# A change to a kernel

A Trainium2 kernel in raw Bass. Each change is traced through the code before it is run; then its result is given, and at the end why.

## The kernel

This version passes the check below.

~~~python
from contextlib import ExitStack
import concourse.bass as bass
from concourse import mybir
F32 = mybir.dt.float32
F32R = mybir.dt.float32r
I32 = mybir.dt.int32
ALU = mybir.AluOpType
ACT = mybir.ActivationFunctionType
AX = mybir.AxisListType
P = 128
SLOTS = 32
ONEHOT = [10, 11, 16, 17, 18]
GROUPS = [[(0, 4)], [(4, 4)], [(12, 4)], [(19, 4)], [(23, 4)], [(8, 2)]]
def features(group):
    return [f + k for f, n in group for k in range(n)]
def plan_steps(T, NU, NOH, NG, ND):
    steps = []
    for n in range(NOH):
        steps.append(("hot", 0, n))
        if 1 <= n <= NG:
            steps.append(("group", 0, n - 1))
    steps += [("group", 0, g) for g in range(NOH - 1, NG)]
    later = [("hot", 1, n) for n in range(NOH)]
    for t in range(T):
        chains = [c for c in ((t - 1,) if t <= ND else ()) if c >= 0] + ([t] if t >= ND else [])
        groups = [("group", t + 1, g) for g in range(NG)] if t + 1 < T else []
        for u in range(NU):
            steps.append(("gram", t, u))
            if t == 0 and u == 1:
                steps.append(later.pop(0))
        for c in chains:
            steps += groups[:1] + [("l1", c)] + groups[1:2] + [("h1", c)] + groups[2:3] + [("l2", c)]
            groups = groups[3:]
        while groups or later:
            steps += [later.pop(0)] if later else []
            steps += groups[:1]
            groups = groups[1:]
    return steps
def dlrm_tower(nc, dense, ids, tables, w1, b1, w2, b2, w3, out):
    B, D = dense.shape
    NF = len(tables) + 1
    N1, N2 = w2.shape
    T = B // P
    HT = T // 2
    HB = HT * P
    NCOL = NF - 1
    NQ = (NCOL + 3) // 4
    GB = 4
    UG = 8
    UB = GB * UG
    NU = P // UB
    GC = GB * NCOL
    BK = 512
    NOH = len(ONEHOT)
    R8 = 8
    RP = tables[ONEHOT[0] - 1].shape[0] // R8
    NG = len(GROUPS)
    NPAIR = NF * (NF - 1) // 2
    ACT_ONLY = 1
    ND = 2
    ACT_CHUNKS = (2, 4, 7)
    OHB = 16
    RAW = 2
    gathered = [f for g in GROUPS for f in features(g) if f]
    assert D == P and N1 == BK and sorted(gathered + ONEHOT) == list(range(1, NF))
    assert all(tables[f - 1].shape[0] == R8 * RP for f in ONEHOT) and w1.shape[0] == 2 * D + NPAIR
    steps = plan_steps(T, NU, NOH, NG, ND)
    banked = [s for s in steps if s[0] in ("hot", "group", "h1")]
    def bank_of(s):
        return banked.index(s) % 2
    def stored_by_act(s):
        return s[0] != "group" or s[1] == 1 or s[2] % 2 == 1
    def stored_count(s):
        return sum(stored_by_act(b) == stored_by_act(s) for b in banked[:banked.index(s) + 1])
    def pair_row(i):
        return D + i * NF - i * (i + 1) // 2
    def pair_runs():
        for i in range(NCOL):
            n, j = pair_row(i) - D, i + 1
            while j < NF:
                k = min(NF - j, P - n % P)
                yield i, j, k, n // P, n % P
                n, j = n + k, j + k
    PACKS = len(list(pair_runs()))
    NK = NPAIR // P + 1
    KR = NPAIR - (NK - 1) * P
    assert 64 <= KR < 96
    def act_stores(t, q):
        return q >= (0, 2, 2, 2)[t]
    def act_builds(h, c):
        return h == 0 and c in ACT_CHUNKS
    def chunks_built(h, n, c, on_act):
        return sum(act_builds(a, k) == on_act
                   for a in range(h + 1) for m in range(NOH if a < h else n + 1)
                   for k in range(R8 if (a, m) != (h, n) else c + 1))
    def next_hot(s):
        m = s[1] * NOH + s[2] + 1
        return (m // NOH, m % NOH) if m < 2 * NOH else None
    def chunk_no(h, n, c):
        return (h * NOH + n) * R8 + c
    with ExitStack() as ctx:
        def sb(name, shape, dt=F32):
            return ctx.enter_context(nc.sbuf_tensor(name, shape, dt))
        def sem(name):
            return ctx.enter_context(nc.semaphore(name))
        ids_i = sb("ids_i", [P, T, NF - 1], I32)
        ids_f = sb("ids_f", [P, T, NF - 1])
        ids_t = sb("ids_t", [NF - 1, B], F32R)
        x_rows = sb("x_rows", [P, T, D])
        rows = sb("rows", [P, 2, len(gathered), D])
        emb_t = sb("emb_t", [P, T, P, SLOTS])
        z = sb("z", [P, 2, NQ, P])
        w_pair = sb("w_pair", [P, NQ, N1])
        zd = sb("zd", [P, 2, NK, P])
        w_d = sb("w_d", [P, NK, N1])
        w_x = sb("w_x", [P, N1])
        w_2 = sb("w_2", [P, N1 // P, N2])
        w_3 = sb("w_3", [P, N2])
        b_2 = sb("b_2", [1, N2])
        ones = sb("ones", [1, P])
        zeros = sb("zeros", [P, 1])
        ident = sb("ident", [P, P])
        ident_r = sb("ident_r", [NF - 1, NF - 1], F32R)
        row_i = sb("row_i", [P, R8], I32)
        row_no = sb("row_no", [P, R8])
        neg_row = sb("neg_row", [P, R8])
        tab = sb("tab", [P, RAW, R8, D])
        tab_hi = sb("tab_hi", [P, NOH, R8, D], F32R)
        tab_lo = sb("tab_lo", [P, NOH, R8, D], F32R)
        hot = sb("hot", [P, OHB, HB], F32R)
        away = sb("away", [P, 2, HB])
        h1 = sb("h1", [P, N1])
        w_xb = h1
        h1_t = sb("h1_t", [P, N1 // P, P])
        h2w = sb("h2w", [P, N2])
        y = sb("y", [P, T])
        ps = ctx.enter_context(nc.psum_tensor("ps", [P, 8, BK], F32))
        ROT, GRAM, H = 0, 2, 6
        IDV, IDA = (2, 6), 4
        ids_in = sem("ids_in")
        x_in = sem("x_in")
        tab_in = [sem(f"tab_in{n}") for n in range(NOH)]
        w_pair_in = sem("w_pair_in")
        w_d_in = sem("w_d_in")
        zd_in = [sem(f"zd_in{t}") for t in range(ND)]
        w_x_in = sem("w_x_in")
        w_2_in = sem("w_2_in")
        small_in = sem("small_in")
        rows_in = [[sem(f"rows_in{t}_{g}") for g in range(NG)] for t in range(T)]
        y_out = sem("y_out")
        zeros_ready = sem("zeros_ready")
        w_pair_zeroed = sem("w_pair_zeroed")
        ident_zeroed = sem("ident_zeroed")
        ident_ready = sem("ident_ready")
        row_i_ready = sem("row_i_ready")
        row_no_ready = sem("row_no_ready")
        pads_ready = sem("pads_ready")
        ids_f_ready = sem("ids_f_ready")
        ids_t_ps = sem("ids_t_ps")
        ids_t_ready = sem("ids_t_ready")
        w_x_ready = sem("w_x_ready")
        ids_bc_dve = sem("ids_bc_dve")
        ids_bc_act = sem("ids_bc_act")
        hi_ready = sem("hi_ready")
        lo_ready = sem("lo_ready")
        hot_dve = sem("hot_dve")
        away_ready = sem("away_ready")
        hot_act = sem("hot_act")
        hot_used = sem("hot_used")
        group_ps = sem("group_ps")
        stored_dve = sem("stored_dve")
        stored_act = sem("stored_act")
        gram_ps = sem("gram_ps")
        z_dve = sem("z_dve")
        z_act = sem("z_act")
        l1_ps = sem("l1_ps")
        h1_ready = sem("h1_ready")
        h1_t_ps = sem("h1_t_ps")
        l2_ps = sem("l2_ps")
        h2w_ready = sem("h2w_ready")
        y_ready = sem("y_ready")
        def wait_stored(eng, s):
            eng.wait_ge(stored_act if stored_by_act(s) else stored_dve, stored_count(s))
        def wait_z(eng, units):
            eng.wait_ge(z_act, units)
            if units > ACT_ONLY * NU:
                eng.wait_ge(z_dve, units - ACT_ONLY * NU)
        def wait_z_free(eng, t):
            if t - 2 < ND:
                eng.wait_ge(zd_in[t - 2], 16 * PACKS)
            else:
                eng.wait_ge(l1_ps, t - 1)
        def z_copies(t, u):
            bank = GRAM + 2 * (u % 2)
            for q in range(GB):
                for r in range(4):
                    nq = len(range(r, NCOL, 4))
                    src = ps[32 * q:32 * q + SLOTS, bank:bank + 2, 0:4 * GC].rearrange(
                        "p k (g c) -> p k g c", g=4)[:, :, :, q * NCOL + r:(q + 1) * NCOL:4]
                    dst = z[32 * r:32 * r + SLOTS, t % 2, 0:nq, u * UB:(u + 1) * UB].rearrange(
                        "p n (k g b) -> p k g b n", k=2, b=GB)[:, :, :, q, :]
                    yield q, src, dst
        def group_copies(s):
            _, t, g = s
            m = 0
            for f0, n in GROUPS[g]:
                yield (emb_t[:, t, :, f0:f0 + n],
                       ps[:, ROT + bank_of(s), m * P:(m + n) * P].rearrange("p (f b) -> p b f", f=n))
                m += n
        block = ctx.enter_context(nc.Block())
        @block.sync
        def _(sp):
            sp.dma_start(ids_i[:], ids.rearrange("(t p) f -> p t f", p=P)).then_inc(ids_in, 16)
            for n, f in enumerate(ONEHOT):
                if n >= RAW:
                    sp.wait_ge(lo_ready, n - RAW + 1)
                sp.dma_start(tab[0:RP, n % RAW], tables[f - 1].rearrange("(p c) d -> p c d", c=R8)).then_inc(tab_in[n], 16)
            sp.dma_start(w_x[:], w1[0:D, :]).then_inc(w_x_in, 16)
            sp.dma_start(w_xb[:], w1[D + NPAIR:, :]).then_inc(w_x_in, 16)
            sp.dma_start(w_d[:, 0:NK - 1, :], w1[D:D + (NK - 1) * P, :].rearrange("(k p) n -> p k n", p=P)).then_inc(w_d_in, 16)
            sp.dma_start(w_d[0:KR, NK - 1, :], w1[D + (NK - 1) * P:D + NPAIR, :]).then_inc(w_d_in, 16)
            sp.dma_start(w_d[KR:KR + 1, NK - 1, :], b1.rearrange("(a n) -> a n", a=1)).then_inc(w_d_in, 16)
            sp.dma_start(w_2[:], w2.rearrange("(c p) n -> p c n", p=P)).then_inc(w_2_in, 16)
            sp.dma_start(b_2[:], b2.rearrange("(a n) -> a n", a=1)).then_inc(small_in, 16)
            sp.dma_start(w_3[:], w3.rearrange("n a -> a n").to_broadcast([P, N2])).then_inc(small_in, 16)
            sp.wait_ge(w_pair_zeroed, 1)
            for i in range(NCOL):
                at = 32 * (i % 4)
                sp.dma_start(w_pair[at + i + 1:at + NF, i // 4, :],
                             w1[pair_row(i):pair_row(i) + NF - 1 - i, :]).then_inc(w_pair_in, 16)
            at = 32 * (NCOL % 4)
            sp.dma_start(w_pair[at:at + 1, NQ - 1, :], b1.rearrange("(a n) -> a n", a=1)).then_inc(w_pair_in, 16)
            sp.wait_ge(pads_ready, 1)
            for t in range(ND):
                wait_z(sp, (t + 1) * NU)
                for i, j, n, k, p in pair_runs():
                    at = 32 * (i % 4) + j
                    sp.dma_start(zd[p:p + n, t % 2, k, :], z[at:at + n, t % 2, i // 4, :]).then_inc(zd_in[t], 16)
            for t in range(T):
                sp.wait_ge(y_ready, t + 1)
                sp.dma_start(out[t * P:(t + 1) * P, :], y[:, t:t + 1]).then_inc(y_out, 16)
            sp.wait_ge(y_out, 16 * T)
        @block.gpsimd
        def _(pool):
            nc.gpsimd.memset(ident[:], 0.0).then_inc(ident_zeroed, 1)
            nc.gpsimd.iota(row_i[:], pattern=[[1, R8]], base=0, channel_multiplier=R8).then_inc(row_i_ready, 1)
            pool.wait_ge(ident_zeroed, 1)
            nc.gpsimd.affine_select(out=ident[:], in_=ident[:], compare_op=ALU.not_equal, fill=1.0, base=0,
                                    pattern=[[-1, P]], channel_multiplier=1).then_inc(ident_ready, 1)
            pool.wait_ge(ids_in, 16)
            for t in range(T):
                if t >= 2:
                    pool.wait_ge(group_ps, (t - 1) * NG)
                for g, group in enumerate(GROUPS):
                    for f in features(group):
                        if f:
                            pool.indirect_dma_start(
                                out=rows[:, t % 2, gathered.index(f), :], out_offset=None, in_=tables[f - 1],
                                in_offset=bass.IndirectOffsetOnAxis(ids_i[:, t, f - 1:f], 0),
                            ).then_inc(rows_in[t][g], 16)
        @block.scalar
        def _(act):
            act.dma_start(x_rows[:], dense.rearrange("(t p) d -> p t d", p=P)).then_inc(x_in, 16)
            act.wait_ge(zeros_ready, 1)
            nc.scalar.copy(w_pair[:].rearrange("p k n -> p (k n)"),
                           zeros[:].to_broadcast([P, NQ * N1])).then_inc(w_pair_zeroed, 1)
            def split_hi(n):
                act.wait_ge(tab_in[n], 16)
                nc.scalar.copy(tab_hi[0:RP, n], tab[0:RP, n % RAW]).then_inc(hi_ready, 1)
            def build_hots(h, n):
                act.wait_ge(ids_bc_act, n + 1)
                def one_hot(c):
                    a = chunks_built(h, n, c, True)
                    act.wait_ge(away_ready, a)
                    k = chunk_no(h, n, c)
                    if k >= OHB:
                        act.wait_ge(hot_used, k - OHB + 1)
                    nc.scalar.activation(hot[0:RP, k % OHB], away[0:RP, a % 2], ACT.Relu, bias=1.0,
                                         scale=-1.0).then_inc(hot_act, 1)
                for m, c in enumerate(ACT_CHUNKS):
                    a = chunks_built(h, n, c, True)
                    if a == 1:
                        act.wait_ge(row_no_ready, 1)
                    if a > 2:
                        act.wait_ge(hot_act, a - 2)
                    nc.scalar.activation(away[0:RP, a % 2], ps[0:RP, IDA + n % 2, 0:HB], ACT.Abs,
                                         bias=neg_row[0:RP, c:c + 1]).then_inc(away_ready, 1)
                    if m:
                        one_hot(ACT_CHUNKS[m - 1])
                one_hot(ACT_CHUNKS[-1])
            def store_hot(s):
                _, h, n = s
                act.wait_ge(hot_used, chunk_no(h, n, R8 - 1) + 1)
                nc.scalar.copy(emb_t[:, h * HT:(h + 1) * HT, :, ONEHOT[n]],
                               ps[:, ROT + bank_of(s), 0:HB].rearrange("p (t b) -> p t b", t=HT)).then_inc(stored_act, 1)
            split_hi(0)
            build_hots(0, 0)
            split_hi(1)
            for s in steps:
                if s[0] == "hot":
                    ahead = next_hot(s)
                    if ahead and ahead[0] == 0:
                        build_hots(*ahead)
                        if ahead[1] + 1 < NOH:
                            split_hi(ahead[1] + 1)
                    store_hot(s)
                if s[0] == "group" and stored_by_act(s):
                    act.wait_ge(group_ps, s[1] * NG + s[2] + 1)
                    copies = list(group_copies(s))
                    for dst, src in copies[:-1]:
                        nc.scalar.copy(dst, src)
                    nc.scalar.copy(*copies[-1]).then_inc(stored_act, 1)
                elif s[0] == "gram":
                    _, t, u = s
                    act.wait_ge(gram_ps, t * NU + u + 1)
                    if u == 0 and t >= 2:
                        wait_z_free(act, t)
                    last = None
                    for q, src, dst in z_copies(t, u):
                        if act_stores(t, q):
                            last = nc.scalar.copy(dst, src)
                    last.then_inc(z_act, 1)
                elif s[0] == "l1":
                    t = s[1]
                    act.wait_ge(l1_ps, t + 1)
                    if t >= 1:
                        act.wait_ge(h1_t_ps, t)
                    nc.scalar.activation(h1[:], ps[:, H, :], ACT.Relu).then_inc(h1_ready, 1)
                elif s[0] == "h1":
                    t = s[1]
                    act.wait_ge(h1_t_ps, t + 1)
                    if t >= 1:
                        act.wait_ge(l2_ps, t)
                    nc.scalar.copy(h1_t[:], ps[:, ROT + bank_of(s), :].rearrange(
                        "p (c b) -> p c b", b=P)).then_inc(stored_act, 1)
        @block.vector
        def _(dve):
            nc.vector.memset(zeros[:], 0.0).then_inc(zeros_ready, 1)
            nc.vector.memset(ones[:], 1.0)
            nc.vector.memset(emb_t[:, 0:HT, :, NF:], 0.0)
            dve.wait_ge(ids_in, 16)
            nc.vector.tensor_copy(ids_f[:], ids_i[:]).then_inc(ids_f_ready, 1)
            dve.wait_ge(ident_ready, 1)
            nc.vector.tensor_copy(ident_r[:], ident[0:NF - 1, 0:NF - 1])
            dve.wait_ge(row_i_ready, 1)
            nc.vector.tensor_scalar(neg_row[:], row_i[:], -1.0, None, ALU.mult)
            nc.vector.tensor_copy(row_no[:], row_i[:]).then_inc(row_no_ready, 1)
            dve.wait_ge(ids_t_ps, 1)
            nc.vector.tensor_copy(ids_t[:], ps[0:NF - 1, IDV[1], :]).then_inc(ids_t_ready, 1)
            dve.wait_ge(row_no_ready, 1)
            def build_hots(h, n):
                dve.wait_ge(ids_bc_dve, h * NOH + n + 1)
                for c in range(R8):
                    if h == 0 and c == 3:
                        dve.wait_ge(hi_ready, n + 1)
                        nc.vector.tensor_tensor(tab_lo[0:RP, n], tab[0:RP, n % RAW], tab_hi[0:RP, n].bitcast(F32),
                                                ALU.subtract).then_inc(lo_ready, 1)
                    if not act_builds(h, c):
                        k = chunk_no(h, n, c)
                        if k >= OHB:
                            dve.wait_ge(hot_used, k - OHB + 1)
                        nc.vector.tensor_scalar(hot[0:RP, k % OHB], ps[0:RP, IDV[h] + n % 2, 0:HB], row_no[0:RP, c:c + 1],
                                                None, ALU.is_equal).then_inc(hot_dve, 1)
            build_hots(0, 0)
            nc.vector.memset(emb_t[:, HT:, :, NF:], 0.0)
            at = 32 * (NCOL % 4)
            nc.vector.memset(z[at:at + 1, :, NQ - 1, :], 1.0)
            nc.vector.memset(zd[64:KR + 1, :, NK - 1, :], 1.0).then_inc(pads_ready, 1)
            for s in steps:
                if s[0] == "hot":
                    if next_hot(s):
                        build_hots(*next_hot(s))
                elif s[0] == "group" and not stored_by_act(s):
                    dve.wait_ge(group_ps, s[1] * NG + s[2] + 1)
                    copies = list(group_copies(s))
                    for dst, src in copies[:-1]:
                        nc.vector.tensor_copy(dst, src)
                    nc.vector.tensor_copy(*copies[-1]).then_inc(stored_dve, 1)
                elif s[0] == "gram":
                    _, t, u = s
                    if (t, u) == (0, 0):
                        dve.wait_ge(w_x_in, 32)
                        nc.vector.tensor_tensor(w_x[:], w_x[:], w_xb[:], ALU.add).then_inc(w_x_ready, 1)
                    if t < ACT_ONLY:
                        continue
                    dve.wait_ge(gram_ps, t * NU + u + 1)
                    if u == 0 and t >= 2:
                        wait_z_free(dve, t)
                    mine = [(dst, src) for q, src, dst in z_copies(t, u) if not act_stores(t, q)]
                    for dst, src in mine[:-1]:
                        nc.vector.tensor_copy(dst, src)
                    nc.vector.tensor_copy(*mine[-1]).then_inc(z_dve, 1)
                elif s[0] == "l2":
                    t = s[1]
                    dve.wait_ge(l2_ps, t + 1)
                    if t == 0:
                        dve.wait_ge(small_in, 32)
                    if t >= 1:
                        dve.wait_ge(y_ready, t)
                    nc.vector.scalar_tensor_tensor(out=h2w[:], in0=ps[:, H, 0:N2], scalar=0.0, in1=w_3[:],
                                                   op0=ALU.max, op1=ALU.mult).then_inc(h2w_ready, 1)
                    dve.wait_ge(h2w_ready, t + 1)
                    nc.vector.tensor_reduce(out=y[:, t:t + 1], in_=h2w[:], axis=AX.X, op=ALU.add).then_inc(y_ready, 1)
        @block.tensor
        def _(pe):
            pe.wait_ge(ids_f_ready, 1)
            pe.wait_ge(ident_ready, 1)
            for t in range(T):
                last = nc.tensor.transpose(ps[0:NF - 1, IDV[1], t * P:(t + 1) * P], ids_f[:, t], ident[:])
            last.then_inc(ids_t_ps, 1)
            def broadcast_ids(h, n):
                f = ONEHOT[n] - 1
                picks = ident_r[:, f:f + 1].to_broadcast([NF - 1, P])
                if n >= 2:
                    pe.wait_ge(hot_dve, chunks_built(h, n - 2, R8 - 1, False))
                    if h == 0:
                        pe.wait_ge(hot_act, chunks_built(0, n - 2, R8 - 1, True))
                cols = ids_t[:, h * HB:(h + 1) * HB]
                nc.tensor.matmul(ps[:, IDV[h] + n % 2, 0:HB], picks, cols, start=True, stop=True).then_inc(ids_bc_dve, 1)
                if h == 0:
                    nc.tensor.matmul(ps[:, IDA + n % 2, 0:HB], picks, cols, start=True, stop=True).then_inc(ids_bc_act, 1)
            def wait_bank(s):
                k = banked.index(s)
                if k >= 2:
                    wait_stored(pe, banked[k - 2])
            pe.wait_ge(ids_t_ready, 1)
            broadcast_ids(0, 0)
            broadcast_ids(0, 1)
            for s in steps:
                if s[0] == "hot":
                    _, h, n = s
                    wait_bank(s)
                    if h == 0:
                        pe.wait_ge(hi_ready, n + 1)
                    bank = ps[:, ROT + bank_of(s), 0:HB]
                    for c in range(R8):
                        on_act = act_builds(h, c)
                        pe.wait_ge(hot_act if on_act else hot_dve, chunks_built(h, n, c, on_act))
                        one_hot = hot[0:RP, chunk_no(h, n, c) % OHB]
                        nc.tensor.matmul(bank, tab_hi[0:RP, n, c], one_hot, start=c == 0, stop=False)
                        if h == 0 and c == 0:
                            pe.wait_ge(lo_ready, n + 1)
                        nc.tensor.matmul(bank, tab_lo[0:RP, n, c], one_hot,
                                         start=False, stop=c == R8 - 1).then_inc(hot_used, 1)
                    if h * NOH + n + 2 < 2 * NOH:
                        broadcast_ids((h * NOH + n + 2) // NOH, (h * NOH + n + 2) % NOH)
                elif s[0] == "group":
                    _, t, g = s
                    feats = features(GROUPS[g])
                    if 0 in feats:
                        pe.wait_ge(x_in, 16)
                    pe.wait_ge(rows_in[t][g], 16 * (len(feats) - (0 in feats)))
                    wait_bank(s)
                    for m, f in enumerate(feats):
                        src = rows[:, t % 2, gathered.index(f), :] if f else x_rows[:, t]
                        last = nc.tensor.transpose(ps[:, ROT + bank_of(s), m * P:(m + 1) * P], src, ident[:])
                    last.then_inc(group_ps, 1)
                elif s[0] == "gram":
                    _, t, u = s
                    if u == 0:
                        if t == 0:
                            pe.wait_ge(pads_ready, 1)
                        for b in [("group", t, g) for g in range(NG)] + [("hot", t // HT, NOH - 1)]:
                            wait_stored(pe, b)
                        if t == 0:
                            pe.wait_ge(hot_dve, chunks_built(0, NOH - 1, R8 - 1, False))
                            pe.wait_ge(hot_act, chunks_built(0, NOH - 1, R8 - 1, True))
                    k = t * NU + u
                    if k >= 2:
                        wait_z(pe, k - 1)
                    for g in range(UG):
                        b0 = u * UB + g * GB
                        last = nc.tensor.matmul(ps[:, GRAM + 2 * (u % 2) + g // 4, g % 4 * GC:(g % 4 + 1) * GC],
                                                emb_t[:, t, b0:b0 + GB, :].rearrange("p b f -> p (b f)"),
                                                emb_t[:, t, b0:b0 + GB, 0:NCOL], start=True, stop=True)
                    last.then_inc(gram_ps, 1)
                elif s[0] == "l1":
                    t = s[1]
                    if t == 0:
                        pe.wait_ge(hot_dve, chunks_built(1, NOH - 1, R8 - 1, False))
                        pe.wait_ge(w_x_ready, 1)
                        pe.wait_ge(w_d_in, 48)
                    else:
                        pe.wait_ge(h2w_ready, t)
                    nc.tensor.matmul(ps[:, H, :], emb_t[:, t, :, 0], w_x[:], start=True, stop=False)
                    if t < ND:
                        pe.wait_ge(zd_in[t], 16 * PACKS)
                        for k in range(NK):
                            used = P if k < NK - 1 else KR + 1
                            last = nc.tensor.matmul(ps[:, H, :], zd[0:used, t % 2, k, :], w_d[0:used, k, :],
                                                    start=False, stop=k == NK - 1)
                    else:
                        if t == ND:
                            pe.wait_ge(w_pair_in, 16 * (NCOL + 1))
                        wait_z(pe, (t + 1) * NU)
                        for k in range(NQ):
                            used = P if k < NQ - 1 else 32 * (NCOL % 4) + 1
                            last = nc.tensor.matmul(ps[:, H, :], z[0:used, t % 2, k, :], w_pair[0:used, k, :],
                                                    start=False, stop=k == NQ - 1)
                    last.then_inc(l1_ps, 1)
                elif s[0] == "h1":
                    t = s[1]
                    pe.wait_ge(h1_ready, t + 1)
                    wait_bank(s)
                    for c in range(N1 // P):
                        last = nc.tensor.transpose(ps[:, ROT + bank_of(s), c * P:(c + 1) * P],
                                                   h1[:, c * P:(c + 1) * P], ident[:])
                    last.then_inc(h1_t_ps, 1)
                elif s[0] == "l2":
                    t = s[1]
                    wait_stored(pe, ("h1", t))
                    if t == 0:
                        pe.wait_ge(w_2_in, 16)
                        pe.wait_ge(small_in, 32)
                    for c in range(N1 // P):
                        nc.tensor.matmul(ps[:, H, 0:N2], h1_t[:, c], w_2[:, c], start=c == 0, stop=False)
                    nc.tensor.matmul(ps[:, H, 0:N2], ones[0:1, :], b_2[0:1, :],
                                     start=False, stop=True).then_inc(l2_ps, 1)
def kernel(**inputs):
    import numpy as _np
    import concourse.bacc as _bacc
    from concourse import mybir as _mybir
    from concourse.bass_utils import run_bass_kernel_spmd as _run
    nc = _bacc.Bacc("TRN2", target_bir_lowering=False, num_devices=1)
    arrays, aps = {}, {}
    tables = [f"tbl_{n}" for n in range(26)]
    for name in ["r_dense_features", "ids", *tables, "W_top1", "b_top1", "W_top2", "b_top2", "W_top3"]:
        a = _np.ascontiguousarray(inputs[name])
        arrays[f"in_{name}_dram"] = a
        aps[name] = nc.dram_tensor(f"in_{name}_dram", a.shape, _mybir.dt.from_np(a.dtype), kind="ExternalInput").ap()
    out = nc.dram_tensor("out_dram", (inputs["r_dense_features"].shape[0], 1), F32, kind="ExternalOutput").ap()
    dlrm_tower(nc, aps["r_dense_features"], aps["ids"], [aps[n] for n in tables], aps["W_top1"], aps["b_top1"],
               aps["W_top2"], aps["b_top2"], aps["W_top3"], out)
    r = _run(nc, [arrays], core_ids=[0])
    return r.results[0]["out_dram"]
~~~

## The check

Each version is built for the chip and then run in the instruction-level simulator with its race detector on. The run must end, and the outputs must be finite and agree with the reference within bounds. A version can fail by a data race, a semaphore race, a deadlock, NaN or inf, wrong values, a read of memory that it has not written, or a refusal by the build. The simulator fills memory that was never written with NaN and refuses most reads of bytes that still belong to an earlier tile.

## Change 1, to the kernel above

~~~diff
--- before.py
+++ after.py
@@ -22,15 +22,15 @@
     steps += [("group", 0, g) for g in range(NOH - 1, NG)]
     later = [("hot", 1, n) for n in range(NOH)]
     for t in range(T):
-        chains = [c for c in ((t - 1,) if t <= ND else ()) if c >= 0] + ([t] if t >= ND else [])
+        tops = [c for c in ((t - 1,) if t <= ND else ()) if c >= 0] + ([t] if t >= ND else [])
         groups = [("group", t + 1, g) for g in range(NG)] if t + 1 < T else []
         for u in range(NU):
             steps.append(("gram", t, u))
             if t == 0 and u == 1:
                 steps.append(later.pop(0))
-        for c in chains:
-            steps += groups[:1] + [("l1", c)] + groups[1:2] + [("h1", c)] + groups[2:3] + [("l2", c)]
-            groups = groups[3:]
+        for c in tops:
+            steps += groups[:1] + [("top", c)] + groups[1:2]
+            groups = groups[2:]
         while groups or later:
             steps += [later.pop(0)] if later else []
             steps += groups[:1]
@@ -65,7 +65,7 @@
     assert D == P and N1 == BK and sorted(gathered + ONEHOT) == list(range(1, NF))
     assert all(tables[f - 1].shape[0] == R8 * RP for f in ONEHOT) and w1.shape[0] == 2 * D + NPAIR
     steps = plan_steps(T, NU, NOH, NG, ND)
-    banked = [s for s in steps if s[0] in ("hot", "group", "h1")]
+    banked = [s for s in steps if s[0] in ("hot", "group")]
     def bank_of(s):
         return banked.index(s) % 2
     def stored_by_act(s):
@@ -81,6 +81,7 @@
                 k = min(NF - j, P - n % P)
                 yield i, j, k, n // P, n % P
                 n, j = n + k, j + k
+    NB = N1 // P
     PACKS = len(list(pair_runs()))
     NK = NPAIR // P + 1
     KR = NPAIR - (NK - 1) * P
@@ -129,9 +130,8 @@
         tab_lo = sb("tab_lo", [P, NOH, R8, D], F32R)
         hot = sb("hot", [P, OHB, HB], F32R)
         away = sb("away", [P, 2, HB])
-        h1 = sb("h1", [P, N1])
-        w_xb = h1
-        h1_t = sb("h1_t", [P, N1 // P, P])
+        w_xb = sb("w_xb", [P, N1])
+        h1_t = sb("h1_t", [P, 2, NB, P])
         h2w = sb("h2w", [P, N2])
         y = sb("y", [P, T])
         ps = ctx.enter_context(nc.psum_tensor("ps", [P, 8, BK], F32))
@@ -175,7 +175,6 @@
         z_act = sem("z_act")
         l1_ps = sem("l1_ps")
         h1_ready = sem("h1_ready")
-        h1_t_ps = sem("h1_t_ps")
         l2_ps = sem("l2_ps")
         h2w_ready = sem("h2w_ready")
         y_ready = sem("y_ready")
@@ -189,7 +188,7 @@
             if t - 2 < ND:
                 eng.wait_ge(zd_in[t - 2], 16 * PACKS)
             else:
-                eng.wait_ge(l1_ps, t - 1)
+                eng.wait_ge(l1_ps, (t - 1) * NB)
         def z_copies(t, u):
             bank = GRAM + 2 * (u % 2)
             for q in range(GB):
@@ -200,6 +199,8 @@
                     dst = z[32 * r:32 * r + SLOTS, t % 2, 0:nq, u * UB:(u + 1) * UB].rearrange(
                         "p n (k g b) -> p k g b n", k=2, b=GB)[:, :, :, q, :]
                     yield q, src, dst
+        def block_ps(c):
+            return ps[:, H + c % 2, c // 2 * P:(c // 2 + 1) * P]
         def group_copies(s):
             _, t, g = s
             m = 0
@@ -320,19 +321,13 @@
                         if act_stores(t, q):
                             last = nc.scalar.copy(dst, src)
                     last.then_inc(z_act, 1)
-                elif s[0] == "l1":
+                elif s[0] == "top":
                     t = s[1]
-                    act.wait_ge(l1_ps, t + 1)
-                    if t >= 1:
-                        act.wait_ge(h1_t_ps, t)
-                    nc.scalar.activation(h1[:], ps[:, H, :], ACT.Relu).then_inc(h1_ready, 1)
-                elif s[0] == "h1":
-                    t = s[1]
-                    act.wait_ge(h1_t_ps, t + 1)
-                    if t >= 1:
-                        act.wait_ge(l2_ps, t)
-                    nc.scalar.copy(h1_t[:], ps[:, ROT + bank_of(s), :].rearrange(
-                        "p (c b) -> p c b", b=P)).then_inc(stored_act, 1)
+                    if t >= 2:
+                        act.wait_ge(l2_ps, t - 1)
+                    for c in range(NB):
+                        act.wait_ge(l1_ps, t * NB + c + 1)
+                        nc.scalar.activation(h1_t[:, t % 2, c], block_ps(c), ACT.Relu).then_inc(h1_ready, 1)
         @block.vector
         def _(dve):
             nc.vector.memset(zeros[:], 0.0).then_inc(zeros_ready, 1)
@@ -390,14 +385,14 @@
                     for dst, src in mine[:-1]:
                         nc.vector.tensor_copy(dst, src)
                     nc.vector.tensor_copy(*mine[-1]).then_inc(z_dve, 1)
-                elif s[0] == "l2":
+                elif s[0] == "top":
                     t = s[1]
                     dve.wait_ge(l2_ps, t + 1)
                     if t == 0:
                         dve.wait_ge(small_in, 32)
                     if t >= 1:
                         dve.wait_ge(y_ready, t)
-                    nc.vector.scalar_tensor_tensor(out=h2w[:], in0=ps[:, H, 0:N2], scalar=0.0, in1=w_3[:],
+                    nc.vector.scalar_tensor_tensor(out=h2w[:], in0=ps[:, H, BK - N2:], scalar=0.0, in1=w_3[:],
                                                    op0=ALU.max, op1=ALU.mult).then_inc(h2w_ready, 1)
                     dve.wait_ge(h2w_ready, t + 1)
                     nc.vector.tensor_reduce(out=y[:, t:t + 1], in_=h2w[:], axis=AX.X, op=ALU.add).then_inc(y_ready, 1)
@@ -474,7 +469,7 @@
                                                 emb_t[:, t, b0:b0 + GB, :].rearrange("p b f -> p (b f)"),
                                                 emb_t[:, t, b0:b0 + GB, 0:NCOL], start=True, stop=True)
                     last.then_inc(gram_ps, 1)
-                elif s[0] == "l1":
+                elif s[0] == "top":
                     t = s[1]
                     if t == 0:
                         pe.wait_ge(hot_dve, chunks_built(1, NOH - 1, R8 - 1, False))
@@ -482,40 +477,35 @@
                         pe.wait_ge(w_d_in, 48)
                     else:
                         pe.wait_ge(h2w_ready, t)
-                    nc.tensor.matmul(ps[:, H, :], emb_t[:, t, :, 0], w_x[:], start=True, stop=False)
                     if t < ND:
-                        pe.wait_ge(zd_in[t], 16 * PACKS)
-                        for k in range(NK):
-                            used = P if k < NK - 1 else KR + 1
-                            last = nc.tensor.matmul(ps[:, H, :], zd[0:used, t % 2, k, :], w_d[0:used, k, :],
-                                                    start=False, stop=k == NK - 1)
+                        pairs = [(zd, w_d, k, P if k < NK - 1 else KR + 1) for k in range(NK)]
                     else:
-                        if t == ND:
-                            pe.wait_ge(w_pair_in, 16 * (NCOL + 1))
-                        wait_z(pe, (t + 1) * NU)
-                        for k in range(NQ):
-                            used = P if k < NQ - 1 else 32 * (NCOL % 4) + 1
-                            last = nc.tensor.matmul(ps[:, H, :], z[0:used, t % 2, k, :], w_pair[0:used, k, :],
-                                                    start=False, stop=k == NQ - 1)
-                    last.then_inc(l1_ps, 1)
-                elif s[0] == "h1":
-                    t = s[1]
-                    pe.wait_ge(h1_ready, t + 1)
-                    wait_bank(s)
-                    for c in range(N1 // P):
-                        last = nc.tensor.transpose(ps[:, ROT + bank_of(s), c * P:(c + 1) * P],
-                                                   h1[:, c * P:(c + 1) * P], ident[:])
-                    last.then_inc(h1_t_ps, 1)
-                elif s[0] == "l2":
-                    t = s[1]
-                    wait_stored(pe, ("h1", t))
+                        pairs = [(z, w_pair, k, P if k < NQ - 1 else 32 * (NCOL % 4) + 1) for k in range(NQ)]
+                    for c in range(NB):
+                        cols = slice(c * P, (c + 1) * P)
+                        if t * NB + c >= 2:
+                            pe.wait_ge(h1_ready, t * NB + c - 1)
+                        nc.tensor.matmul(block_ps(c), w_x[:, cols], emb_t[:, t, :, 0], start=True, stop=False)
+                        if c == 0 and t < ND:
+                            pe.wait_ge(zd_in[t], 16 * PACKS)
+                        elif c == 0:
+                            if t == ND:
+                                pe.wait_ge(w_pair_in, 16 * (NCOL + 1))
+                            wait_z(pe, (t + 1) * NU)
+                        for values, weights, k, used in pairs:
+                            last = nc.tensor.matmul(block_ps(c), weights[0:used, k, cols], values[0:used, t % 2, k, :],
+                                                    start=False, stop=k == len(pairs) - 1)
+                        last.then_inc(l1_ps, 1)
                     if t == 0:
                         pe.wait_ge(w_2_in, 16)
                         pe.wait_ge(small_in, 32)
-                    for c in range(N1 // P):
-                        nc.tensor.matmul(ps[:, H, 0:N2], h1_t[:, c], w_2[:, c], start=c == 0, stop=False)
-                    nc.tensor.matmul(ps[:, H, 0:N2], ones[0:1, :], b_2[0:1, :],
-                                     start=False, stop=True).then_inc(l2_ps, 1)
+                    sums = ps[:, H, BK - N2:]
+                    pe.wait_ge(h1_ready, t * NB + NB - 1)
+                    nc.tensor.matmul(sums, ones[0:1, :], b_2[0:1, :], start=True, stop=False)
+                    for c in range(NB):
+                        pe.wait_ge(h1_ready, t * NB + c + 1)
+                        last = nc.tensor.matmul(sums, h1_t[:, t % 2, c], w_2[:, c], start=False, stop=c == NB - 1)
+                    last.then_inc(l2_ps, 1)
 def kernel(**inputs):
     import numpy as _np
     import concourse.bacc as _bacc
~~~

### Trace

1. The diff, hunk by hunk.
- plan_steps: `l1`, `h1`, `l2` merge into one `top` step with two groups around it.
- `banked` loses `h1`; banks 0 and 1 rotate between hot and group steps only.
- `NB = N1 // P` = 4.
- `h1` goes; `w_xb` gets its own tensor; `h1_t` becomes [P, 2, 4, P].
- `h1_t_ps` is removed.
- `wait_z_free` waits for `l1_ps >= (t-1)*NB`.
- `block_ps(c)`: bank 6 + c%2, columns (c//2)·128 onward.
- ScalarE: four ReLUs from `block_ps(c)` into `h1_t[:, t%2, c]`.
- VectorE reads `ps[:, 6, BK-N2:]`.
- TensorE: transposed layer 1 in four blocks, layer 2 into `sums`.

2. Sizes. 26 tables give NF = 27, NCOL = 26, NQ = 7, NPAIR = 351, NK = 3, KR = 95, NU = 4. `ps[0:NF-1, IDV[1], :]` is copied into `ids_t` [26, B], so B = 512, T = 4, HB = 256. N2 is not printed; w2's shape decides it.

3. SBUF in bytes per partition. The growth is 2048 (`h1_t` 2048 to 4096; `w_xb` replaces `h1`). Sum: ids 416+416, ids_t 2048, x_rows 2048, rows 2·21·512 = 21504, emb_t 65536, z 7168, w_pair 14336, zd 3072, w_d 6144, w_x 2048, ones 512, ident 512, small items about 230, tab 8192, tab_hi and tab_lo 40960, hot 16384, away 2048, w_xb 2048, h1_t 4096: about 199,720. The N2 terms (w_2 16·N2, w_3, b_2, h2w 4·N2 each) add 28·N2. With N2 = 256 the total is about 206,890, under about 208 KiB. With N2 = 512 the old kernel would need about 212,010 and the new 214,050, which is over. The printed lines do not fix N2; 256 fits a 512 → 256 → 1 tower.

4. Schedule. t=0: gram(0,0), gram(0,1), hot(1,0), gram(0,2), gram(0,3), then hot(1,1..4) interleaved with groups (1,·), as before. t=1: grams, g(2,0), top0, g(2,1..5). t=2: tops = [1, 2]: grams, g(3,0), top1, g(3,1), g(3,2), top2, g(3,3..5). t=3: grams, top3. Each group still precedes its gram. `wait_bank` uses `banked[k-2]` and `stored_count` is computed from the new list; ScalarE no longer increments `stored_act` for h1, which agrees with the list.

5. `stop=k == len(pairs) - 1`: k runs 0..2 or 0..6, matching the list length.

6. Banks 6 and 7 also hold the id broadcast for h=1 (`IDV[1] + n % 2`). Are VectorE's reads done before top0 writes? `pe.wait_ge(hot_dve, chunks_built(1, 4, 7, False))` at t=0 covers all h=1 builds in both banks. The copy into `ids_t` from bank 6 is covered by `ids_t_ready`.

7. TensorE write against ScalarE read, t=0. Block 0 writes bank 6 cols 0:128; block 1 writes bank 7 while ScalarE reads bank 6. Block 2 (bank 6, 128:256) waits for `h1_ready >= 1`, the ReLU of block 0. Block 3 (bank 7) waits for ≥ 2, the ReLU of block 1. `sums` (bank 6) waits for ≥ 3, the ReLU of block 2; ScalarE then reads only bank 7. The Trainium skill, page "PSUM — Partial Sum Buffer", states that two engines on one bank and quadrant collide even at disjoint columns, so these waits are needed by bank, and each one is present.

8. Next trip, t=1. Block 0 waits for `h2w_ready >= 1` (VectorE's read of `sums` done) and `h1_ready >= 3`. Block 1 waits for ≥ 4, the ReLU of block 3 of t=0 in bank 7. At t=3: waits 11, 12, 13, 14, then 15 before `sums`, then 13..16. ScalarE gives 16 increments in total, and `l1_ps` reaches 16, ScalarE's last wait (3·4+3+1).

9. ScalarE against VectorE in bank 6. VectorE reads after `l2_ps >= t+1`, which follows `h1_ready >= 4t+4`, so every ReLU of trip t is done. The next ReLU in bank 6 waits on `l1_ps`, which follows `h2w_ready >= t+1`. No overlap arises.

10. Written-bits. The same page states that a `start=True` matmul clears the bits of the whole bank on its quadrants. Block 0's group ends before block 2 starts; block 2 ends before `sums` starts. The bias matmul `ones[0:1,:]`ᵀ·`b_2` writes all 128 partitions with start, and the four following matmuls accumulate with no other start in bank 6 between them. Should N2 exceed 256, `sums` would overlap blocks 0 and 2, which are already read by then.

11. Values. `matmul(block, w_x[:, cols], emb_t[:, t, :, 0])` gives [128 hidden, 128 batch] = w_xᵀ·x. The pair terms use weights[0:used, k, cols] [used,128] as stationary and values [used,128] as moving, both from partition 0. The b1 row meets the row of ones as before. ReLU gives h1ᵀ, [hidden, batch], the layout the old transpose gave, and `h1_t[:, t%2, c]` with `w_2[:, c]` yields [batch, N2]. All operands are fp32; the moving operand has step 32 elements within a partition, which is an element step and legal. Each output is at most one bank.

12. `h1_t` reuse. The writes at t=2 to slot 0 wait for `l2_ps >= 1`, the layer 2 of t=0; t=3 waits for ≥ 2. Reads wait for `h1_ready >= 4t+c+1`.

13. `z` reuse. t=2 and t=3 both satisfy `t-2 < ND`, so they wait on `zd_in`; the `l1_ps` branch is never taken. top2 reads z slot 0 and top3 slot 1, neither rewritten later. `zd` slots are written once.

14. Removed waits. `w_xb` no longer aliases anything; it is loaded under `w_x_in` and read after ≥ 32. `emb_t[:, t, :, 0]` was waited for at gram(t,0). `ones` is written on VectorE before `pads_ready`, which TensorE waits for at gram(0,0).

15. Deadlock. ScalarE's top t needs `l1_ps`, which needs `zd_in[t]` or `wait_z`, fed by gram copies earlier in the same step order. TensorE's `h2w_ready >= t` needs VectorE's top t−1, an earlier step. TensorE's `h1_ready` waits need ScalarE to finish g(2,0) or similar, whose transposes TensorE issued earlier. The sync engine issues `zd` copies before the `y_ready` waits. Every wait points to an earlier step, an earlier block or an earlier part of the same step.

16. Weighing. No fault is certain. The one open item is SBUF space, which fails only if N2 is 512. The riskiest new access is the `sums` write into bank 6 next to ScalarE's read of block 2, closed by `pe.wait_ge(h1_ready, t * NB + NB - 1)`, with the next trip's block 0 closed by `pe.wait_ge(h2w_ready, t)`. The forecast is a pass.

Verdict before the run: it passes the check (chance of passing: 85 in 100).

### Result

The version passed the check.

## Why change 1 passed

A near version failed with a data race:

~~~text
PsumBankConflict: PSUM bank conflict (core 0): Activation READ(ps) and the earlier PE WRITE(ps) both use PSUM bank 6, partitions 0-31, and nothing orders them: the earlier instruction is PE instruction #310 and engine Activation is only synchronized with PE instructions through #303.
Prior Instruction I-1572 :  PE Matmult wait:S[h1_ready]>=2 out=[dt.float32@ps_set+3328:[[4096, 128], [1, 256]]] in=[dt.float32@w_2_set+256:[[1024, 128], [1, 256]], dt.float32@h1_t_set+128:[[1024, 128], [1, 128]]] start_tensor_calc=False stop_tensor_calc=False tile_size=(128, 128) tile_position=(0, 0) 
[cut]
~~~

From that version to this one:

~~~diff
--- before.py
+++ after.py
@@ -501,4 +501,5 @@
                         pe.wait_ge(small_in, 32)
                     sums = ps[:, H, BK - N2:]
+                    pe.wait_ge(h1_ready, t * NB + NB - 1)
                     nc.tensor.matmul(sums, ones[0:1, :], b_2[0:1, :], start=True, stop=False)
                     for c in range(NB):
~~~

The tightest place is PSUM bank 6, which now holds layer-1 blocks 0 and 2 and also `sums`. The rule comes from the Trainium skill, page "PSUM — Partial Sum Buffer": two engines on one bank and quadrant collide even at disjoint columns. The message enforces it per bank and partitions 0-31.

Without `pe.wait_ge(h1_ready, t * NB + NB - 1)`, the bias matmul and the layer-2 matmuls for c = 0 and c = 1 need only `h1_ready` at 2 or less at t = 0, while ScalarE's ReLU of `block_ps(2)`, the third increment, may still read bank 6. The message names I-1572: wait `h1_ready>=2`, output at offset 3328 = 6·512 + 256, 256 wide, inputs `w_2`+256 and `h1_t`+128. That is the c = 1 matmul at t = 0. The ScalarE read is not printed; the counts identify it as the ReLU of block 2, columns 128:256, which waits only on `l1_ps >= 3`. The seven PE instructions after #303, up to #310, are the four matmuls of block 3, the bias matmul, c = 0 and c = 1, so #303 is the last matmul of block 2.

The added wait demands 3 at t = 0, so block 2 is read before the first write to `sums`; block 3 lies in bank 7. The old `l2` step was covered by `wait_stored(pe, ("h1", t))`, which the change removed. On a chip the collision would raise an error or corrupt reads (not run).

The trace in hindsight. The forecast was right. Step 7 decided it: `sums` "waits for ≥ 3, the ReLU of block 2", the same line whose absence gave the near version's conflict; step 16 named it as the riskiest access.

Step 15 has one false detail: ScalarE does not store g(2,0). `stored_by_act` is false for it (t = 2, g even), so VectorE copies it; a group that ScalarE does finish before a `top` step is g(3,1), ahead of top2. The conclusion that no deadlock arises stands.

Step 3 rested on a guess, N2 = 256. The message confirms it: the output of I-1572 is 256 wide and the `w_2` row is 1024 = 4·256. The sum recounts to about 206,900 bytes, and the pass settles the space doubt. With N2 = 256, `sums` covers columns 256:512, so the overlap case in step 10 does not arise.

To carry over. When a change packs a matmul output into a PSUM bank whose other columns ScalarE or VectorE still reads, check that the first matmul into the new region waits for the last read of that bank, not only for its own inputs.
